# A change to a kernel

A Trainium2 kernel in raw Bass. Each change is traced through the code before it is run; then its result is given, and at the end why.

## The inputs

The reference program's inputs, by name, type and shape:

~~~text
dense_ctx: float32 [512, 16]
ids: int32 [512, 32]
tbl_0: float32 [1000, 64]
tbl_1: float32 [1000, 64]
tbl_2: float32 [1250, 64]
tbl_3: float32 [1250, 64]
tbl_4: float32 [12500, 64]
tbl_5: float32 [1250, 64]
tbl_6: float32 [12500, 64]
tbl_7: float32 [125000, 64]
tbl_8: float32 [125000, 64]
tbl_9: float32 [1250, 64]
tbl_10: float32 [1250, 64]
tbl_11: float32 [12500, 64]
tbl_12: float32 [12500, 64]
tbl_13: float32 [1250, 64]
tbl_14: float32 [125000, 64]
tbl_15: float32 [12500, 64]
tbl_16: float32 [1000, 64]
tbl_17: float32 [1000, 64]
tbl_18: float32 [1000, 64]
tbl_19: float32 [12500, 64]
tbl_20: float32 [1000, 64]
tbl_21: float32 [1250, 64]
tbl_22: float32 [1000, 64]
tbl_23: float32 [1250, 64]
tbl_24: float32 [12500, 64]
tbl_25: float32 [12500, 64]
tbl_26: float32 [1000, 64]
tbl_27: float32 [1250, 64]
tbl_28: float32 [1000, 64]
tbl_29: float32 [1000, 64]
tbl_30: float32 [1000, 64]
tbl_31: float32 [1000, 64]
W_top1: float32 [512, 512]
b_top1: float32 [512]
W_top2: float32 [512, 256]
b_top2: float32 [256]
W_top3: float32 [256, 1]
L0_rec_kernel: float32 [64, 496, 64]
~~~

## The kernel

This version passes the check below.

~~~python
from contextlib import ExitStack
import concourse.bass as bass
from concourse import mybir
FP32 = mybir.dt.float32
FP32R = mybir.dt.float32r
INT32 = mybir.dt.int32
ALU = mybir.AluOpType
ACT = mybir.ActivationFunctionType
AX_X = mybir.AxisListType.X
P = 128
FIELDS = 32
EMB = 64
NPAIR = FIELDS * (FIELDS - 1) // 2
GROUP = 4
NGROUP = FIELDS // GROUP
KCOLS = NPAIR * EMB
KCHUNK = 16
CW = KCOLS // KCHUNK
HW = CW // 2
BANK = 512
PIECE = 2 * BANK
SLOTS = 3
PRODS = 6
RAWS = 3
PART = 8
def pair_column(i, j):
    return j * (j - 1) // 2 + i
def plan_pieces():
    pieces = [[(1, 0, 1), (2, 0, 2), (3, 0, 3)], [(4, 0, 4), (5, 0, 5)], [(6, 0, 6), (7, 0, 7)]]
    for j in range(8, FIELDS):
        pieces.append([(j, 0, min(j, 16))])
        if j > 16:
            pieces.append([(j, 16, j)])
    return pieces
def plan_reductions(pieces, last_tile):
    load = {"V": 0.0, "A": 0.0, "T": 0.0}
    kinds = []
    for k, piece in enumerate(pieces):
        n = sum(i1 - i0 for _, i0, i1 in piece)
        load["V"] += 0.0667 * n + 0.068 * len(piece) + 0.09
        load["T"] += 0.056 * n + 0.12
        load["A"] += 0.12
        cost = {"V": 0.0667 * n + 0.068, "A": 0.24 * n, "T": 0.11 * n}
        can = ["V", "A"] + (["T"] if n >= 12 else [])
        if last_tile and k >= len(pieces) - 3:
            can = ["V"]
        best = min(can, key=lambda e: load[e] + cost[e])
        load[best] += cost[best]
        if best == "T":
            load["V"] += 0.2
        kinds.append(best)
    return kinds
def dlrm_tower(nc, dense, ids, tables, k_raw, w1, b1, w2, b2, w3, ident_in, y_out):
    TILES = ids.shape[1]
    D1 = w1.shape[2]
    D2 = w2.shape[2]
    A1, A2 = w1.shape[1], w2.shape[1]
    M1, M2 = D1 // P, D2 // P
    NDENSE = dense.shape[2]
    pieces = plan_pieces()
    NP = len(pieces)
    kinds = [plan_reductions(pieces, t == TILES - 1) for t in range(TILES)]
    width = [sum(i1 - i0 for _, i0, i1 in piece) for piece in pieces]
    col0 = [pair_column(piece[0][1], piece[0][0]) for piece in pieces]
    group_of = [piece[0][0] // GROUP for piece in pieces]
    first_piece = [group_of.index(g) for g in range(NGROUP)]
    chunk_of = [-(-(col0[k] + width[k]) * EMB // CW) - 1 for k in range(NP)]
    def count(kind, t, k):
        n = sum(kinds[s].count(kind) for s in range(t))
        return n + kinds[t][:k + 1].count(kind)
    with ExitStack() as ctx:
        def sb(name, shape, dt=FP32):
            return ctx.enter_context(nc.sbuf_tensor(name, shape, dt))
        def psum(name, shape):
            return ctx.enter_context(nc.psum_tensor(name, shape, FP32))
        def sem(name):
            return ctx.enter_context(nc.semaphore(name))
        ksplit = sb("ksplit", [P, KCOLS], FP32R)
        early = sb("early", [P, max(RAWS * HW, A1 * D1 + A2 * D2)])
        kraw = early[:, 0:RAWS * HW].rearrange("p (s n) -> p s n", s=RAWS)
        w1_sb = early[:, 0:A1 * D1].rearrange("p (a m) -> p a m", a=A1)
        w2_sb = early[:, A1 * D1:A1 * D1 + A2 * D2].rearrange("p (a m) -> p a m", a=A2)
        ids_sb = sb("ids_sb", [P, TILES, FIELDS], INT32)
        emb = sb("emb", [P, 2, FIELDS, EMB])
        twice = sb("twice", [P, 2, GROUP, 2, EMB])
        qhi = sb("qhi", [P, 2, GROUP * P], FP32R)
        qlo = sb("qlo", [P, 2, GROUP * P], FP32R)
        prod = sb("prod", [P, PRODS, PIECE])
        z = sb("z", [P, TILES, D1])
        ident = sb("ident", [P, P])
        w3_sb = sb("w3_sb", [P, M2])
        b1_sb = sb("b1_sb", [P, M1])
        b2_sb = sb("b2_sb", [P, M2])
        act_t = sb("act_t", [P, D1])
        h1_t = sb("h1_t", [P, D1])
        h2_t = sb("h2_t", [P, D2])
        y_sb = sb("y_sb", [1, TILES * P])
        ps_t = psum("ps_t", [P, SLOTS, PIECE])
        ps_q = psum("ps_q", [P, GROUP * P])
        ps_m = psum("ps_m", [P, BANK])
        ids_in = sem("ids_in")
        ident_sem = sem("ident_sem")
        weights_in = sem("weights_in")
        dense_in = sem("dense_in")
        raw_in = [sem(f"raw_in{s}") for s in range(RAWS)]
        emb_in = [[sem(f"emb_in{b}_{g}") for g in range(NGROUP)] for b in range(2)]
        khi_done = sem("khi_done")
        klo_done = sem("klo_done")
        twice_done = sem("twice_done")
        turned = sem("turned")
        qhi_done = sem("qhi_done")
        qlo_done = sem("qlo_done")
        pairs_done = sem("pairs_done")
        mult_done = sem("mult_done")
        vsum_done = sem("vsum_done")
        asum_done = sem("asum_done")
        tsum_done = sem("tsum_done")
        tfinal_done = sem("tfinal_done")
        tower_mm = sem("tower_mm")
        tower_act = sem("tower_act")
        y_stored = sem("y_stored")
        TOWER = 4
        TOWER_AT = [6, 9, 12, 15]
        T_LAG = 3
        F_LAG = 4
        def side_steps(t, k):
            steps = []
            if t < TILES and k - T_LAG >= 0 and kinds[t][k - T_LAG] == "T":
                steps.append(("T", t, k - T_LAG))
            if t > 0 and k < T_LAG and kinds[t - 1][NP + k - T_LAG] == "T":
                steps.append(("T", t - 1, NP + k - T_LAG))
            if t > 0 and k in TOWER_AT:
                steps.append(("M", t - 1, TOWER_AT.index(k)))
            return steps
        users = [u for t in range(TILES + 1) for k in range(NP if t < TILES else TOWER_AT[-1] + 1)
                 for u in side_steps(t, k)]
        assert len(set(users)) == len(users)
        def wait_ps_m_free(pe, user):
            n = users.index(user)
            if n == 0:
                return
            kind, t, k = users[n - 1]
            if kind == "T":
                pe.wait_ge(tfinal_done, count("T", t, k))
            else:
                pe.wait_ge(tower_act, t * TOWER + k + 1)
        K_AHEAD = 4
        def chunks_at(k):
            if k < 0:
                return range(0, K_AHEAD)
            return range(K_AHEAD + k, K_AHEAD + k + 1) if K_AHEAD + k < KCHUNK else range(0)
        block = ctx.enter_context(nc.Block())
        @block.sync
        def _(sp):
            sp.dma_start(ids_sb[:], ids).then_inc(ids_in, 16)
            for c in range(KCHUNK):
                if c >= RAWS:
                    sp.wait_ge(klo_done, c - RAWS + 1)
                sp.dma_start(kraw[:, c % RAWS, :], k_raw[c]).then_inc(raw_in[c % RAWS], 16)
                if c == 0:
                    sp.dma_start(ident[:], ident_in).then_inc(ident_sem, 16)
            sp.dma_start(z[:, :, NPAIR:NPAIR + NDENSE], dense).then_inc(dense_in, 16)
            sp.wait_ge(klo_done, KCHUNK)
            sp.dma_start(w1_sb, w1).then_inc(weights_in, 16)
            sp.dma_start(w2_sb, w2).then_inc(weights_in, 16)
            sp.dma_start(w3_sb[:], w3).then_inc(weights_in, 16)
            sp.dma_start(b1_sb[:], b1).then_inc(weights_in, 16)
            sp.dma_start(b2_sb[:], b2).then_inc(weights_in, 16)
            sp.wait_ge(tower_act, TILES * TOWER)
            sp.dma_start(y_out, y_sb[:]).then_inc(y_stored, 16)
            sp.wait_ge(y_stored, 16)
        @block.gpsimd
        def _(pool):
            pool.wait_ge(ids_in, 16)
            for t in range(TILES):
                if t >= 2:
                    pool.wait_ge(mult_done, (t - 1) * NP)
                for f in range(FIELDS):
                    pool.indirect_dma_start(
                        emb[:, t % 2, f, :], None, tables[f],
                        bass.IndirectOffsetOnAxis(ap=ids_sb[:, t, f:f + 1], axis=0),
                    ).then_inc(emb_in[t % 2][f // GROUP], 16)
        def wait_emb(eng, t, g):
            eng.wait_ge(emb_in[t % 2][g], 16 * GROUP * (t // 2 + 1))
        @block.scalar
        def _(act):
            def split_chunk(c):
                act.wait_ge(raw_in[c % RAWS], 16 * (c // RAWS + 1))
                for half in range(2):
                    o = c * CW + half * HW
                    rows = slice(half * 64, half * 64 + 64)
                    last = act.activation(ksplit[rows, o:o + HW], kraw[rows, c % RAWS, :], ACT.Copy)
                last.then_inc(khi_done, 1)
            def double_rows(n):
                t, g = divmod(n, NGROUP)
                wait_emb(act, t, g)
                if n >= 2:
                    act.wait_ge(turned, n - 1)
                src = emb[:, t % 2, GROUP * g:GROUP * (g + 1), :]
                act.activation(twice[:, n % 2], src.unsqueeze(2).broadcast_to([P, GROUP, 2, EMB]),
                               ACT.Copy).then_inc(twice_done, 1)
            def high_q(n):
                t, g = divmod(n, NGROUP)
                act.wait_ge(turned, n + 1)
                if n >= 2:
                    s, h = divmod(n - 2, NGROUP)
                    act.wait_ge(pairs_done, s * NP + (first_piece[h + 1] if h + 1 < NGROUP else NP))
                act.activation(qhi[:, n % 2], ps_q[:], ACT.Copy).then_inc(qhi_done, 1)
            def tower(t, step):
                act.wait_ge(tower_mm, t * TOWER + step + 1)
                if step == 0:
                    last = act.activation(act_t[:], ps_m[:], ACT.Copy)
                elif step == 1:
                    act.wait_ge(weights_in, 80)
                    for m in range(M1):
                        last = act.activation(h1_t[:, m * P:(m + 1) * P], ps_m[:, m * P:(m + 1) * P],
                                              ACT.Relu, bias=b1_sb[:, m:m + 1])
                elif step == 2:
                    for m in range(M2):
                        last = act.activation(h2_t[:, m * P:(m + 1) * P], ps_m[:, m * P:(m + 1) * P],
                                              ACT.Relu, bias=b2_sb[:, m:m + 1])
                else:
                    last = act.activation(y_sb[:, t * P:(t + 1) * P], ps_m[0:1, 0:P], ACT.Copy)
                last.then_inc(tower_act, 1)
            def sum_piece(t, k):
                act.wait_ge(mult_done, t * NP + k + 1)
                for c in range(width[k]):
                    src = prod[:, (t * NP + k) % PRODS, c * EMB:(c + 1) * EMB]
                    last = act.activation(src, src, ACT.Copy, accum_out=z[:, t, col0[k] + c:col0[k] + c + 1])
                last.then_inc(asum_done, 1)
            for c in chunks_at(-1):
                split_chunk(c)
            double_rows(0)
            high_q(0)
            for t in range(TILES):
                for k in range(NP):
                    g = group_of[k]
                    n = t * NGROUP + g + 1
                    if t > 0 and k in TOWER_AT:
                        tower(t - 1, TOWER_AT.index(k))
                    if k == first_piece[g] and n < TILES * NGROUP:
                        double_rows(n)
                    if k == first_piece[g] and n < TILES * NGROUP:
                        high_q(n)
                    if t == 0:
                        for c in chunks_at(k):
                            split_chunk(c)
                    if kinds[t][k] == "A":
                        sum_piece(t, k)
            for step in range(TOWER):
                tower(TILES - 1, step)
        @block.vector
        def _(dve):
            def split_chunk(c):
                dve.wait_ge(khi_done, c + 1)
                for half in range(2):
                    o = c * CW + half * HW
                    rows = slice(half * 64, half * 64 + 64)
                    other = slice(64 - half * 64, 128 - half * 64)
                    last = dve.tensor_tensor(ksplit[other, o:o + HW], kraw[rows, c % RAWS, :],
                                             ksplit[rows, o:o + HW], ALU.subtract)
                last.then_inc(klo_done, 1)
            def low_q(n):
                dve.wait_ge(qhi_done, n + 1)
                dve.tensor_tensor(qlo[:, n % 2], ps_q[:], qhi[:, n % 2], ALU.subtract).then_inc(qlo_done, 1)
            def multiply(t, k):
                n = t * NP + k
                if n >= PRODS:
                    s, h = divmod(n - PRODS, NP)
                    done = {"V": vsum_done, "A": asum_done, "T": tsum_done}[kinds[s][h]]
                    dve.wait_ge(done, count(kinds[s][h], s, h))
                dve.wait_ge(pairs_done, n + 1)
                o = 0
                for j, i0, i1 in pieces[k]:
                    w = (i1 - i0) * EMB
                    last = dve.tensor_tensor(
                        prod[:, n % PRODS, o:o + w], ps_t[:, n % SLOTS, o:o + w],
                        emb[:, t % 2, i0:i1, :].rearrange("p i e -> p (i e)"), ALU.mult)
                    o += w
                last.then_inc(mult_done, 1)
            def sum_piece(t, k):
                dve.wait_ge(mult_done, t * NP + k + 1)
                src = prod[:, (t * NP + k) % PRODS, 0:width[k] * EMB].rearrange("p (n e) -> p n e", e=EMB)
                dve.tensor_reduce(z[:, t, col0[k]:col0[k] + width[k]], src, AX_X, ALU.add).then_inc(vsum_done, 1)
            def finish_sum(t, k):
                dve.wait_ge(tsum_done, count("T", t, k))
                src = ps_m[:, 0:width[k] * PART].rearrange("p (n r) -> p n r", r=PART)
                dve.tensor_reduce(z[:, t, col0[k]:col0[k] + width[k]], src, AX_X, ALU.add).then_inc(tfinal_done, 1)
            for c in chunks_at(-1):
                split_chunk(c)
            low_q(0)
            for t in range(TILES):
                for k in range(NP):
                    multiply(t, k)
                    if t == 0:
                        for c in chunks_at(k):
                            split_chunk(c)
                    for lag, kind, do in ((1, "V", sum_piece), (F_LAG, "T", finish_sum)):
                        s, h = divmod(t * NP + k - lag, NP)
                        if s >= 0 and kinds[s][h] == kind:
                            do(s, h)
                    g = group_of[k]
                    n = t * NGROUP + g + 1
                    if k == first_piece[g] and n < TILES * NGROUP:
                        low_q(n)
            t = TILES - 1
            for lag, kind, do in ((F_LAG, "T", finish_sum), (1, "V", sum_piece)):
                for h in range(NP - lag, NP):
                    if kinds[t][h] == kind:
                        do(t, h)
        @block.tensor
        def _(pe):
            def turn(n):
                pe.wait_ge(twice_done, n + 1)
                if n >= 1:
                    pe.wait_ge(qlo_done, n)
                for f in range(GROUP):
                    last = pe.transpose(ps_q[:, f * P:(f + 1) * P],
                                        twice[:, n % 2, f].rearrange("p a e -> p (a e)"), ident[:])
                last.then_inc(turned, 1)
            def bilinear(t, k):
                n = t * NP + k
                if k == first_piece[group_of[k]]:
                    pe.wait_ge(qlo_done, t * NGROUP + group_of[k] + 1)
                if t == 0:
                    pe.wait_ge(klo_done, chunk_of[k] + 1)
                if n >= SLOTS:
                    pe.wait_ge(mult_done, n - SLOTS + 1)
                q = (t * NGROUP + group_of[k]) % 2
                o = 0
                for j, i0, i1 in pieces[k]:
                    f = j % GROUP
                    i = i0
                    while i < i1:
                        w = min((i1 - i) * EMB, BANK - o % BANK)
                        src = pair_column(i, j) * EMB
                        dst = ps_t[:, n % SLOTS, o:o + w]
                        pe.matmul(dst, qhi[:, q, f * P:(f + 1) * P], ksplit[:, src:src + w],
                                  start=True, stop=False)
                        last = pe.matmul(dst, qlo[:, q, f * P:(f + 1) * P], ksplit[:, src:src + w],
                                         start=False, stop=True)
                        o += w
                        i += w // EMB
                last.then_inc(pairs_done, 1)
            def sum_piece(t, k):
                wait_ps_m_free(pe, ("T", t, k))
                pe.wait_ge(mult_done, t * NP + k + 1)
                w = width[k]
                src = prod[:, (t * NP + k) % PRODS, 0:w * EMB].rearrange("p (n s r) -> p s n r", n=w, r=PART)
                dst = ps_m[:, 0:w * PART].rearrange("p (n r) -> p n r", r=PART)
                for s in range(EMB // PART):
                    last = pe.matmul(dst, ident[:], src[:, s], start=(s == 0), stop=(s == EMB // PART - 1))
                last.then_inc(tsum_done, 1)
            def tower(t, step):
                wait_ps_m_free(pe, ("M", t, step))
                if step == 0:
                    pe.wait_ge(vsum_done, count("V", t, NP - 1))
                    pe.wait_ge(asum_done, count("A", t, NP - 1))
                    pe.wait_ge(tfinal_done, count("T", t, NP - 1))
                    pe.wait_ge(dense_in, 16)
                    for a in range(A1):
                        last = pe.transpose(ps_m[:, a * P:(a + 1) * P], z[:, t, a * P:(a + 1) * P], ident[:])
                elif step == 1:
                    pe.wait_ge(weights_in, 80)
                    pe.wait_ge(tower_act, t * TOWER + step)
                    for m in range(M1):
                        for a in range(A1):
                            last = pe.matmul(ps_m[:, m * P:(m + 1) * P], w1_sb[:, a, m * P:(m + 1) * P],
                                             act_t[:, a * P:(a + 1) * P], start=(a == 0), stop=(a == A1 - 1))
                elif step == 2:
                    pe.wait_ge(tower_act, t * TOWER + step)
                    for m in range(M2):
                        for a in range(A2):
                            last = pe.matmul(ps_m[:, m * P:(m + 1) * P], w2_sb[:, a, m * P:(m + 1) * P],
                                             h1_t[:, a * P:(a + 1) * P], start=(a == 0), stop=(a == A2 - 1))
                else:
                    pe.wait_ge(tower_act, t * TOWER + step)
                    for a in range(M2):
                        last = pe.matmul(ps_m[0:1, 0:P], w3_sb[:, a:a + 1], h2_t[:, a * P:(a + 1) * P],
                                         start=(a == 0), stop=(a == M2 - 1))
                last.then_inc(tower_mm, 1)
            def side(t, k):
                for kind, s, what in side_steps(t, k):
                    (sum_piece if kind == "T" else tower)(s, what)
            pe.wait_ge(ident_sem, 16)
            turn(0)
            for t in range(TILES):
                for k in range(NP):
                    bilinear(t, k)
                    g = group_of[k]
                    n = t * NGROUP + g + 1
                    if k == first_piece[g] and n < TILES * NGROUP:
                        turn(n)
                    side(t, k)
            for k in range(TOWER_AT[-1] + 1):
                side(TILES, k)
def kernel(dense_ctx, ids, W_top1, b_top1, W_top2, b_top2, W_top3, L0_rec_kernel, **tbls):
    import numpy as np
    import concourse.bacc as bacc
    from concourse.bass_utils import run_bass_kernel_spmd
    batch = ids.shape[0]
    tiles = batch // P
    row, col = np.triu_indices(FIELDS, k=1)
    order = np.lexsort((row, col))
    k = np.asarray(L0_rec_kernel)[:, order, :].reshape(EMB, KCHUNK, 2, HW)
    w1 = np.asarray(W_top1)
    w1 = np.concatenate([w1[:NPAIR][order], w1[NPAIR:]], axis=0)
    w2 = np.asarray(W_top2)
    def by_partition(a):
        return np.ascontiguousarray(a.reshape(-1, P, a.shape[1]).transpose(1, 0, 2))
    ins = {
        "dense": by_partition(np.asarray(dense_ctx)),
        "ids": by_partition(np.asarray(ids)),
        **{f"tbl_{f}": np.ascontiguousarray(tbls[f"tbl_{f}"]) for f in range(FIELDS)},
        "k_raw": np.ascontiguousarray(k.transpose(1, 2, 0, 3).reshape(KCHUNK, P, HW)),
        "w1": by_partition(w1),
        "b1": np.ascontiguousarray(np.asarray(b_top1).reshape(-1, P).T),
        "w2": by_partition(w2),
        "b2": np.ascontiguousarray(np.asarray(b_top2).reshape(-1, P).T),
        "w3": np.ascontiguousarray(np.asarray(W_top3).reshape(-1, P).T),
        "identity": np.eye(P, dtype=np.float32),
    }
    nc = bacc.Bacc("TRN2", target_bir_lowering=False, num_devices=1)
    ap = {n: nc.dram_tensor(n, a.shape, mybir.dt.from_np(a.dtype), kind="ExternalInput").ap() for n, a in ins.items()}
    y = nc.dram_tensor("y", (1, batch), FP32, kind="ExternalOutput").ap()
    dlrm_tower(nc, ap["dense"], ap["ids"], [ap[f"tbl_{f}"] for f in range(FIELDS)], ap["k_raw"], ap["w1"], ap["b1"],
               ap["w2"], ap["b2"], ap["w3"], ap["identity"], y)
    out = run_bass_kernel_spmd(nc, [ins], core_ids=[0])
    return out.results[0]["y"].reshape(batch, 1)
~~~

## The check

Each version is built for the chip and then run in the instruction-level simulator with its race detector on. The run must end, and the outputs must be finite and agree with the reference within bounds. A version can fail by a data race, a semaphore race, a deadlock, NaN or inf, wrong values, a read of memory that it has not written, or a refusal by the build. The simulator fills memory that was never written with NaN and refuses most reads of bytes that still belong to an earlier tile. The race detector takes semaphore waits and drains, with what follows from them, as order. Queue order serves between TensorE's matmuls and transposes, except in the row-tile case below; on another engine it does not order a compute instruction's write after an earlier compute instruction's read, whatever the distance. It also counts as data races, when nothing orders them, two engines on one PSUM bank and 32-partition quadrant, reads included; two matmuls from different row tiles of one tiling mode into one bank and quadrant; and two Pool instructions in which different Q7 cores both read or both write the same 16 partitions, the cores being counted from each operand's start partition. A wait on an engine's compute instruction covers its earlier compute instructions. Most reads of SBUF or PSUM bytes last written under another tensor's name are refused, padding included.

## Change 1, to the kernel above

~~~diff
--- before.py
+++ after.py
@@ -22,6 +22,7 @@
 SLOTS = 3
 PRODS = 6
 RAWS = 3
+QS = 4
 PART = 8
 def pair_column(i, j):
     return j * (j - 1) // 2 + i
@@ -32,21 +33,24 @@
         if j > 16:
             pieces.append([(j, 16, j)])
     return pieces
-def plan_reductions(pieces, last_tile):
-    load = {"V": 0.0, "A": 0.0, "T": 0.0}
+def plan_reductions(pieces, tile, tiles, not_t):
+    load = {"V": 0.0, "A": 0.0, "T": 0.0, "G": 0.0}
     kinds = []
     for k, piece in enumerate(pieces):
         n = sum(i1 - i0 for _, i0, i1 in piece)
-        load["V"] += 0.0667 * n + 0.068 * len(piece) + 0.09
-        load["T"] += 0.056 * n + 0.12
-        load["A"] += 0.12
-        cost = {"V": 0.0667 * n + 0.068, "A": 0.24 * n, "T": 0.11 * n}
-        can = ["V", "A"] + (["T"] if n >= 12 else [])
-        if last_tile and k >= len(pieces) - 3:
+        load["V"] += 0.0667 * n + 0.068 * len(piece) + (0.11 if tile else 0.9)
+        load["T"] += 0.060 * n + 0.22
+        load["A"] += 0.2 if tile else 0.9
+        load["G"] += 0.8
+        cost = {"V": 0.0667 * n + 0.068, "A": 0.24 * n, "T": 0.11 * n, "G": 0.122 * n + 0.3}
+        can = ["V", "A"] + (["T", "G"] if n >= 12 else [])
+        if tile and k in not_t:
+            can.remove("T") if "T" in can else None
+        if tile == tiles - 1 and k >= len(pieces) - 3:
             can = ["V"]
         best = min(can, key=lambda e: load[e] + cost[e])
         load[best] += cost[best]
-        if best == "T":
+        if best in "TG":
             load["V"] += 0.2
         kinds.append(best)
     return kinds
@@ -57,9 +61,15 @@
     A1, A2 = w1.shape[1], w2.shape[1]
     M1, M2 = D1 // P, D2 // P
     NDENSE = dense.shape[2]
+    TOWER = 4
+    TOWER_AT = [6, 9, 12, 15]
+    T_LAG = 3
+    G_LAG = 4
+    F_LAG = 4
+    NOT_T = [at - T_LAG for at in TOWER_AT]
     pieces = plan_pieces()
     NP = len(pieces)
-    kinds = [plan_reductions(pieces, t == TILES - 1) for t in range(TILES)]
+    kinds = [plan_reductions(pieces, t, TILES, NOT_T) for t in range(TILES)]
     width = [sum(i1 - i0 for _, i0, i1 in piece) for piece in pieces]
     col0 = [pair_column(piece[0][1], piece[0][0]) for piece in pieces]
     group_of = [piece[0][0] // GROUP for piece in pieces]
@@ -83,30 +93,29 @@
         ids_sb = sb("ids_sb", [P, TILES, FIELDS], INT32)
         emb = sb("emb", [P, 2, FIELDS, EMB])
         twice = sb("twice", [P, 2, GROUP, 2, EMB])
-        qhi = sb("qhi", [P, 2, GROUP * P], FP32R)
-        qlo = sb("qlo", [P, 2, GROUP * P], FP32R)
+        qhi = sb("qhi", [P, QS, GROUP * P], FP32R)
+        qlo = sb("qlo", [P, QS, GROUP * P], FP32R)
         prod = sb("prod", [P, PRODS, PIECE])
-        z = sb("z", [P, TILES, D1])
+        z = sb("z", [P, 2, D1])
         ident = sb("ident", [P, P])
         w3_sb = sb("w3_sb", [P, M2])
         b1_sb = sb("b1_sb", [P, M1])
         b2_sb = sb("b2_sb", [P, M2])
         act_t = sb("act_t", [P, D1])
         h1_t = sb("h1_t", [P, D1])
-        h2_t = sb("h2_t", [P, D2])
-        y_sb = sb("y_sb", [1, TILES * P])
+        y_sb = sb("y_sb", [1, 2, P])
         ps_t = psum("ps_t", [P, SLOTS, PIECE])
         ps_q = psum("ps_q", [P, GROUP * P])
         ps_m = psum("ps_m", [P, BANK])
         ids_in = sem("ids_in")
         ident_sem = sem("ident_sem")
         weights_in = sem("weights_in")
-        dense_in = sem("dense_in")
+        dense_in = [sem(f"dense_in{b}") for b in range(2)]
         raw_in = [sem(f"raw_in{s}") for s in range(RAWS)]
         emb_in = [[sem(f"emb_in{b}_{g}") for g in range(NGROUP)] for b in range(2)]
         khi_done = sem("khi_done")
         klo_done = sem("klo_done")
-        twice_done = sem("twice_done")
+        twice_in = [sem(f"twice_in{b}") for b in range(2)]
         turned = sem("turned")
         qhi_done = sem("qhi_done")
         qlo_done = sem("qlo_done")
@@ -115,14 +124,12 @@
         vsum_done = sem("vsum_done")
         asum_done = sem("asum_done")
         tsum_done = sem("tsum_done")
+        gsum_step = sem("gsum_step")
         tfinal_done = sem("tfinal_done")
+        gfinal_done = sem("gfinal_done")
         tower_mm = sem("tower_mm")
         tower_act = sem("tower_act")
-        y_stored = sem("y_stored")
-        TOWER = 4
-        TOWER_AT = [6, 9, 12, 15]
-        T_LAG = 3
-        F_LAG = 4
+        y_stored = [sem(f"y_stored{b}") for b in range(2)]
         def side_steps(t, k):
             steps = []
             if t < TILES and k - T_LAG >= 0 and kinds[t][k - T_LAG] == "T":
@@ -149,39 +156,97 @@
             if k < 0:
                 return range(0, K_AHEAD)
             return range(K_AHEAD + k, K_AHEAD + k + 1) if K_AHEAD + k < KCHUNK else range(0)
+        def wait_emb(eng, t, g):
+            eng.wait_ge(emb_in[t % 2][g], 16 * GROUP * (t // 2 + 1))
+        TURN_AT = [{0: 1, 2: 2, 5: 3, 9: 4, 14: 5, 20: 6, 27: 7} if t == 0 else
+                   {1: 3, 5: 4, 9: 5, 14: 6, 20: 7} for t in range(TILES)]
+        TURN_AT = [{k: t * NGROUP + g for k, g in at.items()} for t, at in enumerate(TURN_AT)]
+        for t, at in enumerate(TURN_AT):
+            if t + 1 < TILES:
+                at.update({k: (t + 1) * NGROUP + g for k, g in {31: 0, 35: 1, 39: 2}.items()})
+        HALVINGS = (EMB // PART).bit_length() - 1
         block = ctx.enter_context(nc.Block())
         @block.sync
         def _(sp):
-            sp.dma_start(ids_sb[:], ids).then_inc(ids_in, 16)
-            for c in range(KCHUNK):
+            def load_chunk(c):
                 if c >= RAWS:
                     sp.wait_ge(klo_done, c - RAWS + 1)
                 sp.dma_start(kraw[:, c % RAWS, :], k_raw[c]).then_inc(raw_in[c % RAWS], 16)
-                if c == 0:
-                    sp.dma_start(ident[:], ident_in).then_inc(ident_sem, 16)
-            sp.dma_start(z[:, :, NPAIR:NPAIR + NDENSE], dense).then_inc(dense_in, 16)
-            sp.wait_ge(klo_done, KCHUNK)
-            sp.dma_start(w1_sb, w1).then_inc(weights_in, 16)
-            sp.dma_start(w2_sb, w2).then_inc(weights_in, 16)
+            def double_rows(n):
+                t, g = divmod(n, NGROUP)
+                wait_emb(sp, t, g)
+                if n >= 2:
+                    sp.wait_ge(turned, n - 1)
+                src = emb[:, t % 2, GROUP * g:GROUP * (g + 1), :]
+                for copy in range(2):
+                    sp.dma_start(twice[:, n % 2, :, copy, :], src).then_inc(twice_in[n % 2], 16)
+            def load_dense(t):
+                if t >= 2:
+                    sp.wait_ge(tower_mm, (t - 2) * TOWER + 1)
+                sp.dma_start(z[:, t % 2, NPAIR:NPAIR + NDENSE], dense[:, t]).then_inc(dense_in[t % 2], 16)
+            def store_y(t):
+                sp.wait_ge(tower_act, (t + 1) * TOWER)
+                sp.dma_start(y_out[:, t * P:(t + 1) * P], y_sb[:, t % 2, :]).then_inc(y_stored[t % 2], 16)
+            sp.dma_start(ids_sb[:], ids).then_inc(ids_in, 16)
+            for c in range(RAWS):
+                load_chunk(c)
+            sp.dma_start(ident[:], ident_in).then_inc(ident_sem, 16)
             sp.dma_start(w3_sb[:], w3).then_inc(weights_in, 16)
             sp.dma_start(b1_sb[:], b1).then_inc(weights_in, 16)
             sp.dma_start(b2_sb[:], b2).then_inc(weights_in, 16)
-            sp.wait_ge(tower_act, TILES * TOWER)
-            sp.dma_start(y_out, y_sb[:]).then_inc(y_stored, 16)
-            sp.wait_ge(y_stored, 16)
+            load_dense(0)
+            load_dense(1)
+            double_rows(0)
+            load_chunk(RAWS)
+            double_rows(1)
+            for t in range(TILES):
+                for k in range(NP):
+                    if t == 0 and RAWS + 1 + k < KCHUNK:
+                        load_chunk(RAWS + 1 + k)
+                    if t == 0 and RAWS + 1 + k == KCHUNK:
+                        sp.wait_ge(klo_done, KCHUNK)
+                        sp.dma_start(w1_sb, w1).then_inc(weights_in, 16)
+                        sp.dma_start(w2_sb, w2).then_inc(weights_in, 16)
+                    n = TURN_AT[t].get(k + 1)
+                    if n is not None and n < TILES * NGROUP:
+                        double_rows(n)
+                    if t > 0 and k == TOWER_AT[-1] + 1:
+                        store_y(t - 1)
+                    if t >= 1 and t + 1 < TILES and k == TOWER_AT[0] + 1:
+                        load_dense(t + 1)
+            store_y(TILES - 1)
+            sp.wait_ge(y_stored[0], 16 * ((TILES + 1) // 2))
+            sp.wait_ge(y_stored[1], 16 * (TILES // 2))
         @block.gpsimd
         def _(pool):
+            steps = [0]
+            def gather(t, f):
+                if t >= 2 and f == 0:
+                    pool.wait_ge(mult_done, (t - 1) * NP)
+                pool.indirect_dma_start(
+                    emb[:, t % 2, f, :], None, tables[f],
+                    bass.IndirectOffsetOnAxis(ap=ids_sb[:, t, f:f + 1], axis=0),
+                ).then_inc(emb_in[t % 2][f // GROUP], 16)
+            def halve(t, k):
+                pool.wait_ge(mult_done, t * NP + k + 1)
+                v = prod[:, (t * NP + k) % PRODS, 0:width[k] * EMB].rearrange("p (n e) -> p n e", e=EMB)
+                w = EMB // 2
+                while w >= PART:
+                    if w < EMB // 2:
+                        pool.wait_ge(gsum_step, steps[0])
+                    pool.tensor_tensor(v[:, :, 0:w], v[:, :, 0:w], v[:, :, w:2 * w], ALU.add).then_inc(gsum_step, 1)
+                    steps[0] += 1
+                    w //= 2
             pool.wait_ge(ids_in, 16)
+            for f in range(FIELDS):
+                gather(0, f)
             for t in range(TILES):
-                if t >= 2:
-                    pool.wait_ge(mult_done, (t - 1) * NP)
-                for f in range(FIELDS):
-                    pool.indirect_dma_start(
-                        emb[:, t % 2, f, :], None, tables[f],
-                        bass.IndirectOffsetOnAxis(ap=ids_sb[:, t, f:f + 1], axis=0),
-                    ).then_inc(emb_in[t % 2][f // GROUP], 16)
-        def wait_emb(eng, t, g):
-            eng.wait_ge(emb_in[t % 2][g], 16 * GROUP * (t // 2 + 1))
+                for k in range(NP):
+                    if kinds[t][k] == "G":
+                        halve(t, k)
+                    if t + 1 < TILES:
+                        for f in range(k * FIELDS // NP, (k + 1) * FIELDS // NP):
+                            gather(t + 1, f)
         @block.scalar
         def _(act):
             def split_chunk(c):
@@ -191,21 +256,13 @@
                     rows = slice(half * 64, half * 64 + 64)
                     last = act.activation(ksplit[rows, o:o + HW], kraw[rows, c % RAWS, :], ACT.Copy)
                 last.then_inc(khi_done, 1)
-            def double_rows(n):
-                t, g = divmod(n, NGROUP)
-                wait_emb(act, t, g)
-                if n >= 2:
-                    act.wait_ge(turned, n - 1)
-                src = emb[:, t % 2, GROUP * g:GROUP * (g + 1), :]
-                act.activation(twice[:, n % 2], src.unsqueeze(2).broadcast_to([P, GROUP, 2, EMB]),
-                               ACT.Copy).then_inc(twice_done, 1)
             def high_q(n):
                 t, g = divmod(n, NGROUP)
                 act.wait_ge(turned, n + 1)
-                if n >= 2:
-                    s, h = divmod(n - 2, NGROUP)
+                if n >= QS:
+                    s, h = divmod(n - QS, NGROUP)
                     act.wait_ge(pairs_done, s * NP + (first_piece[h + 1] if h + 1 < NGROUP else NP))
-                act.activation(qhi[:, n % 2], ps_q[:], ACT.Copy).then_inc(qhi_done, 1)
+                act.activation(qhi[:, n % QS], ps_q[:], ACT.Copy).then_inc(qhi_done, 1)
             def tower(t, step):
                 act.wait_ge(tower_mm, t * TOWER + step + 1)
                 if step == 0:
@@ -217,31 +274,29 @@
                                               ACT.Relu, bias=b1_sb[:, m:m + 1])
                 elif step == 2:
                     for m in range(M2):
-                        last = act.activation(h2_t[:, m * P:(m + 1) * P], ps_m[:, m * P:(m + 1) * P],
+                        last = act.activation(act_t[:, m * P:(m + 1) * P], ps_m[:, m * P:(m + 1) * P],
                                               ACT.Relu, bias=b2_sb[:, m:m + 1])
                 else:
-                    last = act.activation(y_sb[:, t * P:(t + 1) * P], ps_m[0:1, 0:P], ACT.Copy)
+                    if t >= 2:
+                        act.wait_ge(y_stored[t % 2], 16 * (t // 2))
+                    last = act.activation(y_sb[:, t % 2, :], ps_m[0:1, 0:P], ACT.Copy)
                 last.then_inc(tower_act, 1)
             def sum_piece(t, k):
                 act.wait_ge(mult_done, t * NP + k + 1)
                 for c in range(width[k]):
                     src = prod[:, (t * NP + k) % PRODS, c * EMB:(c + 1) * EMB]
-                    last = act.activation(src, src, ACT.Copy, accum_out=z[:, t, col0[k] + c:col0[k] + c + 1])
+                    last = act.activation(src, src, ACT.Copy, accum_out=z[:, t % 2, col0[k] + c:col0[k] + c + 1])
                 last.then_inc(asum_done, 1)
             for c in chunks_at(-1):
                 split_chunk(c)
-            double_rows(0)
             high_q(0)
+            high_q(1)
             for t in range(TILES):
                 for k in range(NP):
-                    g = group_of[k]
-                    n = t * NGROUP + g + 1
-                    if t > 0 and k in TOWER_AT:
-                        tower(t - 1, TOWER_AT.index(k))
-                    if k == first_piece[g] and n < TILES * NGROUP:
-                        double_rows(n)
-                    if k == first_piece[g] and n < TILES * NGROUP:
-                        high_q(n)
+                    if t > 0 and k + 2 in TOWER_AT:
+                        tower(t - 1, TOWER_AT.index(k + 2))
+                    if k + 1 in TURN_AT[t]:
+                        high_q(TURN_AT[t][k + 1])
                     if t == 0:
                         for c in chunks_at(k):
                             split_chunk(c)
@@ -262,12 +317,14 @@
                 last.then_inc(klo_done, 1)
             def low_q(n):
                 dve.wait_ge(qhi_done, n + 1)
-                dve.tensor_tensor(qlo[:, n % 2], ps_q[:], qhi[:, n % 2], ALU.subtract).then_inc(qlo_done, 1)
+                dve.tensor_tensor(qlo[:, n % QS], ps_q[:], qhi[:, n % QS], ALU.subtract).then_inc(qlo_done, 1)
             def multiply(t, k):
                 n = t * NP + k
+                if t >= 2 and k == 0:
+                    dve.wait_ge(tower_mm, (t - 2) * TOWER + 1)
                 if n >= PRODS:
                     s, h = divmod(n - PRODS, NP)
-                    done = {"V": vsum_done, "A": asum_done, "T": tsum_done}[kinds[s][h]]
+                    done = {"V": vsum_done, "A": asum_done, "T": tsum_done, "G": gfinal_done}[kinds[s][h]]
                     dve.wait_ge(done, count(kinds[s][h], s, h))
                 dve.wait_ge(pairs_done, n + 1)
                 o = 0
@@ -281,11 +338,16 @@
             def sum_piece(t, k):
                 dve.wait_ge(mult_done, t * NP + k + 1)
                 src = prod[:, (t * NP + k) % PRODS, 0:width[k] * EMB].rearrange("p (n e) -> p n e", e=EMB)
-                dve.tensor_reduce(z[:, t, col0[k]:col0[k] + width[k]], src, AX_X, ALU.add).then_inc(vsum_done, 1)
+                dve.tensor_reduce(z[:, t % 2, col0[k]:col0[k] + width[k]], src, AX_X, ALU.add).then_inc(vsum_done, 1)
             def finish_sum(t, k):
                 dve.wait_ge(tsum_done, count("T", t, k))
                 src = ps_m[:, 0:width[k] * PART].rearrange("p (n r) -> p n r", r=PART)
-                dve.tensor_reduce(z[:, t, col0[k]:col0[k] + width[k]], src, AX_X, ALU.add).then_inc(tfinal_done, 1)
+                dve.tensor_reduce(z[:, t % 2, col0[k]:col0[k] + width[k]], src, AX_X, ALU.add).then_inc(tfinal_done, 1)
+            def finish_halved(t, k):
+                dve.wait_ge(gsum_step, HALVINGS * count("G", t, k))
+                src = prod[:, (t * NP + k) % PRODS, 0:width[k] * EMB].rearrange("p (n e) -> p n e", e=EMB)
+                dve.tensor_reduce(z[:, t % 2, col0[k]:col0[k] + width[k]], src[:, :, 0:PART],
+                                  AX_X, ALU.add).then_inc(gfinal_done, 1)
             for c in chunks_at(-1):
                 split_chunk(c)
             low_q(0)
@@ -295,23 +357,21 @@
                     if t == 0:
                         for c in chunks_at(k):
                             split_chunk(c)
-                    for lag, kind, do in ((1, "V", sum_piece), (F_LAG, "T", finish_sum)):
+                    for lag, kind, do in ((1, "V", sum_piece), (F_LAG, "T", finish_sum), (G_LAG, "G", finish_halved)):
                         s, h = divmod(t * NP + k - lag, NP)
                         if s >= 0 and kinds[s][h] == kind:
                             do(s, h)
-                    g = group_of[k]
-                    n = t * NGROUP + g + 1
-                    if k == first_piece[g] and n < TILES * NGROUP:
-                        low_q(n)
+                    if k in TURN_AT[t]:
+                        low_q(TURN_AT[t][k])
             t = TILES - 1
-            for lag, kind, do in ((F_LAG, "T", finish_sum), (1, "V", sum_piece)):
+            for lag, kind, do in ((G_LAG, "G", finish_halved), (F_LAG, "T", finish_sum), (1, "V", sum_piece)):
                 for h in range(NP - lag, NP):
                     if kinds[t][h] == kind:
                         do(t, h)
         @block.tensor
         def _(pe):
             def turn(n):
-                pe.wait_ge(twice_done, n + 1)
+                pe.wait_ge(twice_in[n % 2], 32 * (n // 2 + 1))
                 if n >= 1:
                     pe.wait_ge(qlo_done, n)
                 for f in range(GROUP):
@@ -326,7 +386,7 @@
                     pe.wait_ge(klo_done, chunk_of[k] + 1)
                 if n >= SLOTS:
                     pe.wait_ge(mult_done, n - SLOTS + 1)
-                q = (t * NGROUP + group_of[k]) % 2
+                q = (t * NGROUP + group_of[k]) % QS
                 o = 0
                 for j, i0, i1 in pieces[k]:
                     f = j % GROUP
@@ -357,9 +417,10 @@
                     pe.wait_ge(vsum_done, count("V", t, NP - 1))
                     pe.wait_ge(asum_done, count("A", t, NP - 1))
                     pe.wait_ge(tfinal_done, count("T", t, NP - 1))
-                    pe.wait_ge(dense_in, 16)
+                    pe.wait_ge(gfinal_done, count("G", t, NP - 1))
+                    pe.wait_ge(dense_in[t % 2], 16 * (t // 2 + 1))
                     for a in range(A1):
-                        last = pe.transpose(ps_m[:, a * P:(a + 1) * P], z[:, t, a * P:(a + 1) * P], ident[:])
+                        last = pe.transpose(ps_m[:, a * P:(a + 1) * P], z[:, t % 2, a * P:(a + 1) * P], ident[:])
                 elif step == 1:
                     pe.wait_ge(weights_in, 80)
                     pe.wait_ge(tower_act, t * TOWER + step)
@@ -376,7 +437,7 @@
                 else:
                     pe.wait_ge(tower_act, t * TOWER + step)
                     for a in range(M2):
-                        last = pe.matmul(ps_m[0:1, 0:P], w3_sb[:, a:a + 1], h2_t[:, a * P:(a + 1) * P],
+                        last = pe.matmul(ps_m[0:1, 0:P], w3_sb[:, a:a + 1], act_t[:, a * P:(a + 1) * P],
                                          start=(a == 0), stop=(a == M2 - 1))
                 last.then_inc(tower_mm, 1)
             def side(t, k):
@@ -387,10 +448,8 @@
             for t in range(TILES):
                 for k in range(NP):
                     bilinear(t, k)
-                    g = group_of[k]
-                    n = t * NGROUP + g + 1
-                    if k == first_piece[g] and n < TILES * NGROUP:
-                        turn(n)
+                    if k in TURN_AT[t]:
+                        turn(TURN_AT[t][k])
                     side(t, k)
             for k in range(TOWER_AT[-1] + 1):
                 side(TILES, k)
~~~

### Trace

1. The diff in order.
 - `QS = 4`: `qhi`/`qlo` grow from 2 to 4 slots.
 - `plan_reductions`: new kind "G", new costs, `not_t` = [3, 6, 9, 12].
 - `z` becomes [P, 2, D1], `y_sb` [1, 2, P]; `h2_t` goes, and step 2 writes `act_t`.
 - Semaphores: `dense_in`, `twice_in` and `y_stored` become pairs; `gsum_step`, `gfinal_done` are new.
 - `TURN_AT` replaces the `first_piece` schedule.
 - SP: `double_rows` as DMAs, `load_dense`, `store_y`, weights moved.
 - Pool: gathers interleaved with `halve`.
 - ACT, DVE, PE: new turn points and modulo indices.

2. Piece indices. Pieces 0–2 hold j=1..7; j=8..16 are pieces 3–11; j=17..31 have two each, pieces 12–41, so NP=42. `group_of`: piece 0 has j=1, group 0; piece 1 has j=4, group 1; piece 2 has j=6, group 1; pieces 3–6 group 2; 7–10 group 3; 11 (j=16) and 12–17 (17..19) group 4; 18–25 group 5; 26–33 group 6; 34–41 group 7. `first_piece` = [0,1,3,7,11,18,26,34].

3. `TURN_AT`. For t=0: {0:1, 2:2, 5:3, 9:4, 14:5, 20:6, 27:7, 31:8, 35:9, 39:10}. For t≥1: {1:3, 5:4, 9:5, 14:6, 20:7, 31:.., 35:.., 39:..}. Group g must be turned before `first_piece[g]`: t=0 1@0<1, 2@2<3, 3@5<7, 4@9<11, 5@14<18, 6@20<26, 7@27<34. For t≥1, 3@1<7, 4@5<11, 5@9<18, 6@14<26, 7@20<34; groups 0..2 came at 31, 35, 39 of the tile before. Every n appears once in increasing order, so `turned`, `qhi_done` and `qlo_done` count right. At the last tile, 31.. are not added. The lookahead is satisfied.

4. `qhi` slot reuse. `high_q(n)` waits `pairs_done` for the end of group n-4. For n=8 (tile 1 group 0, piece 31): n-4=4, ends at `first_piece[5]`=18. For n=10 at piece 39: group 6 ends at 34. For t=1, n=11 at piece 1: group 7 of tile 0 ends at 42, done before. n=15 at piece 20: group 3 ends at 11. n=7 at t=0 piece 27: group 3, 11. All past. `qlo` is written after `qhi_done`, hence after the same wait.

5. ACT issues `high_q` at k+1 in `TURN_AT`, one piece early, and `high_q(1)` before the loop. Does k=0 appear in `TURN_AT[t]` for t≥1? No. For t=0, key 0 is n=1, covered by the explicit call. SP double_rows likewise: explicit 0 and 1, then k+1. PE turn(1) sits after bilinear(0,0), which needs qlo_done 1 and klo_done 1: chunk_of[0] is ceil(6*64/1984)-1=0. ACT at `high_q(1)` has issued splits 0–3 only. SP does `load_chunk(0..2)`, ident, w3, b1, b2, dense, `double_rows(0)`, `load_chunk(3)` which waits klo_done 1, fine; then `double_rows(1)` waits emb group 1.
 DVE runs splits 0–3, then low_q(0), multiply(0,0). ACT split 3 waits raw_in[0]≥32: load_chunk(3) follows double_rows(0), which waits only gathers. No cycle.

6. SP in tile 0: at k, load_chunk(4+k) waits klo_done≥2+k; DVE has splits 0–3 and k+4 after multiply(0,k). At k=0 chunk 4 waits 2; at k=1 chunk 5 waits 3, n=TURN_AT[2]=2: double_rows(2) waits turned≥1. At k=4, double_rows(3) waits turned 2, which is turn(1) at piece 0. DVE multiply(0,5) needs chunk_of[5], col 36..46 → 2944/1984 → chunk 1. At piece 11: 120..136 → 8704 → chunk 4. Chunks stay ahead. At k=12, 4+12=16: waits klo_done 16; DVE split 15 comes after multiply(0,11). The PE by piece 11 needs turn 4 at piece 9, doubled at SP k=8. Fine. Then double_rows(5) at k=13 follows; turn(5) at piece 14. ACT's split 15 comes at k=11, before high_q(5) at k=13. No cycle.

7. `wait_ge(weights_in, 80)`: five loads, 80 only when all complete. `early` is overwritten after klo_done 16; ACT reads precede through khi_done. `twice_in[b]` waits 32*(n//2+1): two 16s per n. Could the next n's DMAs meet it? n+2 waits turned≥n+1, after PE's turn(n) passed its wait. Ordered. `emb` readers are SP and DVE. Do both copies read emb before refill? Refill of t waits mult_done (t-1)*NP; the last multiply of t-2 follows PE and so twice_in. Ordered.

8. Does DVE wait on emb anywhere? Multiply waits pairs_done, which follows turned and twice_in for all groups up to j's, via SP's wait_emb; i<j lies in groups at or below. Covered.
 `emb_in` increments for t+2 come after mult_done of tile t, after SP's waits. The wait stays sound.

9. Pool deadlock and lateness. The gathers for tile t+1 start at k=1 of tile t: range(0, 0)=empty at k=0; f=0 at k=1 (42 pieces, 32 fields). It waits mult_done t*NP, so emb[(t+1)%2] is free. Does halve(t,k) block gathers needed earlier? SP double_rows(8) at k=30 of tile 0 needs group 0 (f 0..3), gathered by k=5. Group 2 (f 8..11) by k=15, needed at 38. Tile-t group 7 gathered in tile t-1 k=41: needs halve of earlier pieces, mult_done only. Fine.

10. `halve`: in-place `v[:, :, 0:w] += v[:, :, w:2w]` on `prod`, FP32, all SBUF. w=32,16,8: three steps; HALVINGS=(64//8).bit_length()-1=3. First step waits mult_done. Between successive G pieces different slots are used. gsum_step increments from Pool in program order; consecutive steps wait steps[0]. Does the first step of the next piece run before the last step of the previous piece completes? It has no gsum_step wait, so the next piece's step may overlap with the previous one's last step; both are Pool increments on one engine. Different slots, each core on its own partitions from start 0, so no cross-core conflict. `finish_halved` waits 3*count; in-engine order carries it.

11. `finish_halved` at G_LAG=4; the slot is reused at n+6, wait gfinal_done with count. Multiply n+6 follows finish at n+4 in DVE order. T: PE sum after bilinear k+3, finish at k+4. tail loops: the final G and T pieces are reduced after NP-4. The last three pieces are "V".
 Across tiles, T and G drains at tile t+1 k<4, while z slot t%2 is separate. Tower M at `TOWER_AT` piece 6.

12. ps_m with TOWER: ACT issues `tower(t-1)` at k+2 in TOWER_AT: k=4,7,10,13, before PE's piece 6. ACT then blocks at k=4 until PE's tower step 0 after bilinear(t,6) and side. PE bilinear(t,6) needs mult_done of piece 3; multiply(t,3) needs slot n-6, from the previous tile's piece 39 (kind V or A). multiply(t,6) needs piece 0 of t; if A, ACT did it at k=0. PE bilinear(t,6) needs multiply(t,3) only, and turn n. Turn at PE pieces 1 and 5: turn(4 of t) at piece 5 needs qlo_done of g=3; low_q(3) DVE at k=1, high_q(3) at ACT k=0. Turn(4) itself does not need high_q(4), which ACT runs at k=4, after tower step 0. So PE reaches step 0 at piece 6. Tower step 0 needs asum count of t-1, earlier on ACT.

13. DVE low_q(4) at k=5 waits qhi_done from ACT k=4 after the tower, which needs PE side(t,6), after bilinear(t,6) needing mult_done 4 of the tile, DVE done at k=3. It also needs tfinal of t-1 (finish by k=3 for pieces ≤41, lag 4) and sums preceding it on ps_m: users include T pieces at k-3 = 3..: side_steps at k=5 handles piece 2 (width 6+7=13≥12, may be T), whose finish_sum comes at DVE k=6, after low_q at k=5!

14. That closes a cycle if kinds[t][2] is "T", t≥1: DVE at low_q(k=5) waits ACT's high_q, behind tower step 0, behind PE tower(6), behind `wait_ps_m_free` for T piece 2, whose finish is DVE k=6. Likewise piece 1 (width 9) cannot be T; piece 0 has 6. Is piece 2 T? `not_t` = 3, 6, 9, 12 does not bar it. Run the plan for t≥1. k=0: n=6; V=.4002+.204+.11=.714, T=.58, A=.2, G=.8; V cost .468→1.182, A 1.44→1.64; V=1.182. k=1: n=9; V+=.600+.136+.11→2.029, T=1.34, A=.4, G=1.6; V .668→2.697, A 2.16→2.56: A=2.56. k=2: n=13; V+=.867+.136+.11→3.142, T=2.34, A=2.76, G=2.4; T+1.43=3.77, G+1.886=4.286, V+.935=4.077, A 5.88. Best is T.

15. So piece 2 is T in each t≥1. Recheck: DVE at k=5 does multiply, then sums (T at h=1: none), then low_q. ACT at k=4 does tower before high_q. PE after bilinear(t,5): turn(t's 4), then side(5): T piece 2, matmuls; side(6): piece 3 barred from T; M step 0 waits `tfinal_done ≥ count("T", t, 2)`. That increment is DVE k=6, after low_q(t*8+4) which waits qhi_done from ACT, blocked in tower step 0 on tower_mm. The cycle is PE→DVE→ACT→PE.

16. Does ACT really call that turn at k=4? k+2=6 in TOWER_AT gives tower step 0; k+1=5 in TURN_AT[1] gives high_q(12), after it. Yes. This holds if TILES≥2, which the pair of y_stored semaphores and load_dense(1) presume.

17. Weighing: the other places (z reuse by tower_mm, y_sb by y_stored, act_t by tower order) show ordering waits. The cycle at tile 1, piece 5 is independent of timing, so the forecast is a hang.

Verdict before the run: it deadlocks (chance of passing: 5 in 100).

### Result

The version deadlocked.

~~~text
DeadlockException: Deadlock detected!
simulate(): machine quiescent with 10 timeline(s) still parked — deadlock:
  Core 0: DVE waits for ACT, ACT waits for PE, PE waits for DVE.
  Core 0: DVE is stuck at I-1952 (TensorTensor, kernel.py:320): qhi_done (Sem129) is 12 and must be >= 13. ACT I-1034 (Activation, kernel.py:265) would add 1, but comes 2 instructions after I-1031, where ACT is stuck; 19 more instructions would add to it.
  Core 0: ACT is stuck at I-1031 (Activation, kernel.py:269): tower_mm (Sem139) is 0 and must be >= 1. PE I-3018 (Matmult, kernel.py:423) would add 1, but comes 6 instructions after I-3012, where PE is stuck; 15 more instructions would add to it.
  Core 0: PE is stuck at I-3012 (EventSemaphore, just before kernel.py:423): tfinal_done (Sem137) is 13 and must be >= 14. DVE I-1959 (TensorReduce, kernel.py:345) would add 1, but comes 4 instructions after I-1952, where DVE is stuck; 20 more instructions would add to it.
  Core 0: SP is stuck at I-142 (DMACopy, kernel.py:186): tower_mm (Sem139) is 0 and must be >= 1. PE I-3018 (Matmult, kernel.py:423) would add 1, but comes 6 instructions after I-3012, where PE is stuck; 15 more instructions would add to it.
  Co
~~~

## Trying a fix

Step 15 found this: `qhi_done` 12 of 13, `tower_mm` 0 of 1, `tfinal_done` 13 of 14 are its three links. ACT must run `high_q` before `tower`. The same swap covers `k=13`, where piece 11, if "T", would close the cycle through `low_q` at 14. The message is cut.

~~~diff
--- before.py
+++ after.py
@@ -294,8 +294,8 @@
             for t in range(TILES):
                 for k in range(NP):
+                    if k + 1 in TURN_AT[t]:
+                        high_q(TURN_AT[t][k + 1])
                     if t > 0 and k + 2 in TOWER_AT:
                         tower(t - 1, TOWER_AT.index(k + 2))
-                    if k + 1 in TURN_AT[t]:
-                        high_q(TURN_AT[t][k + 1])
                     if t == 0:
                         for c in chunks_at(k):
~~~

`high_q(12)` now needs only `turn(12)` at PE piece 5, which precedes tower step 0, so DVE passes `low_q(12)` and reaches the finish of piece 2. The turn at piece 14 likewise precedes step 3. At piece 9, DVE would finish piece 5, were it "T", before `low_q`, so step 1 is safe. Slot waits keep their order. The remaining risk is a race in the later tiles, which the deadlock kept the run from reaching. Chance of passing: 84 in 100.

The patched version passed the check.

The run confirms that the cycle is gone and that no race follows; it was not run on a chip. The swap cures the fault and keeps the rest of the change, giving up only the tower's place ahead of `high_q`. "needs only `turn(12)`" is false: `high_q(12)` also waits for `pairs_done` ≥ 43, met once piece 0 of tile 1 is done. At `k=13` nothing was broken: the plan makes piece 11 "V" in tile 1.

## Why change 1 failed

The rule comes from the code and the message: each engine issues its stream in order, so no wait may depend, through other engines, on a later instruction of its own stream. Before the change ACT issued the towers at k = 6, 9, 12 and 15 and no turn fell on k = 5, so piece 2 was finished before the next `low_q`. The Trainium skill's page on debugging hangs lists unsatisfiable semaphore waits as a cause, so a chip would hang too (not run).

The trace in hindsight. The forecast of a deadlock was right. Steps 13 to 16 decided it, and the plan arithmetic of step 14, which gives T for piece 2, holds.

Step 6 is false in "col 36..46": piece 5 is j = 10, so its columns are 45..55. 55 × 64 = 3520, and the chunk is still 1.

Step 10 is false in "different slots": in tile 1 the plan makes piece 12 and then piece 24 "G", and both use slot 0. This does no harm, because `multiply(1, 18)` waits for `gfinal_done` of piece 12 and `multiply(1, 24)` follows it.

Step 12 is false in "(kind V or A)": piece 39 has width 14, so the plan also allows T or G except in the last tile, where it is V; in tile 0 it comes out G.

Step 16 presumed TILES ≥ 2; the message confirms a second tile by reaching `low_q(12)`. The trace named no second fault, and the patched version showed none.

To carry over. When a change moves one engine's blocking step earlier in its stream, or moves a step that other engines wait for later, follow the waits behind it through the other engines. Check that none needs an instruction the same engine issues later, including the previous user of a shared PSUM bank.
